# A change to a kernel

A Trainium2 kernel in Tile. Each change is traced through the code before it is run; then its result is given, and at the end why.

## The inputs

From the reference program:

~~~python
kernel_name = 'mk_pixart_seq_d4_seqx_r8_29a4b3'
~~~

The reference program's inputs, by name, type and shape:

~~~text
x: float32 [128, 64, 128]
ctx_1024: float32 [128, 64, 128]
cond_1024: float32 [128, 128]
L0_xcond_Wq: float32 [128, 128]
L0_xcond_bq: float32 [128]
L0_xcond_Wkv: float32 [128, 256]
L0_xcond_bkv: float32 [256]
L0_xcond_Wp: float32 [128, 128]
L0_xcond_bp: float32 [128]
L0_xcond_Wss_q: float32 [128, 256]
L0_xcond_bss_q: float32 [256]
L0_xcond_Wss_kv: float32 [128, 256]
L0_xcond_bss_kv: float32 [256]
L1_xcond_W_mod: float32 [128, 768]
L1_xcond_b_mod: float32 [768]
L1_xcond_W_qkv: float32 [128, 384]
L1_xcond_b_qkv: float32 [384]
L1_xcond_W_proj: float32 [128, 128]
L1_xcond_b_proj: float32 [128]
L1_xcond_W_qc: float32 [128, 128]
L1_xcond_b_qc: float32 [128]
L1_xcond_W_kvc: float32 [128, 256]
L1_xcond_b_kvc: float32 [256]
L1_xcond_W_cproj: float32 [128, 128]
L1_xcond_b_cproj: float32 [128]
L1_xcond_W_mlp1: float32 [128, 512]
L1_xcond_b_mlp1: float32 [512]
L1_xcond_W_mlp2: float32 [512, 128]
L1_xcond_b_mlp2: float32 [128]
L2_xcond_w_ada: float32 [128, 1152]
L2_xcond_b_ada: float32 [1152]
L2_xcond_w_qkv: float32 [128, 384]
L2_xcond_b_qkv: float32 [384]
L2_xcond_w_so: float32 [128, 128]
L2_xcond_b_so: float32 [128]
L2_xcond_w_q: float32 [128, 128]
L2_xcond_b_q: float32 [128]
L2_xcond_w_kv: float32 [128, 256]
L2_xcond_b_kv: float32 [256]
L2_xcond_w_co: float32 [128, 128]
L2_xcond_b_co: float32 [128]
L2_xcond_w_m1: float32 [128, 1024]
L2_xcond_b_m1: float32 [1024]
L2_xcond_w_m2: float32 [512, 128]
L2_xcond_b_m2: float32 [128]
L3_xcond_adaln_w: float32 [128, 768]
L3_xcond_adaln_b: float32 [768]
L3_xcond_qkv_w: float32 [128, 384]
L3_xcond_qkv_b: float32 [384]
L3_xcond_sa_proj_w: float32 [128, 128]
L3_xcond_sa_proj_b: float32 [128]
L3_xcond_q_w: float32 [128, 128]
L3_xcond_q_b: float32 [128]
L3_xcond_kv_w: float32 [128, 256]
L3_xcond_kv_b: float32 [256]
L3_xcond_ca_proj_w: float32 [128, 128]
L3_xcond_ca_proj_b: float32 [128]
L3_xcond_fc1_w: float32 [128, 512]
L3_xcond_fc1_b: float32 [512]
L3_xcond_fc2_w: float32 [512, 128]
L3_xcond_fc2_b: float32 [128]
~~~

## The kernel

This version passes the check below. Parts that the changes do not touch are left out, as marked.

~~~python
import math
import random
from contextlib import ExitStack
import concourse.bass as bass
import concourse.tile as tile
from concourse import mybir
from concourse.masks import make_identity
from concourse._compat import with_exitstack
F32 = mybir.dt.float32
AF = mybir.ActivationFunctionType
ALU = mybir.AluOpType
AX = mybir.AxisListType
P = 128
B, S, D = 128, 64, 128
NH, HD = 16, 8
NG = 4
CB = 8
T = CB * S
NCHUNK = B // CB
NT = T // P
NPAIR = CB // 2
N_ATTN = 7
TOPK = 16
MLP = 512
LANES = 8
NJ = MLP // P
TRIES = 48
NSOME = 30
NQBD, NPROB, NVAL = 3, 8, 4
SCALE = 1.0 / math.sqrt(HD)
REC_HI, REC_LO = 2.0**64, 2.0**-100
GONE = -(2.0**126)
BIASES = [
    ("L0_xcond_bss_q", 2), ("L0_xcond_bss_kv", 2), ("L1_xcond_b_mod", 6),
    ("L2_xcond_b_ada", 9), ("L3_xcond_adaln_b", 6),
    ("L0_xcond_bq", 1), ("L0_xcond_bkv", 2), ("L0_xcond_bp", 1),
    ("L1_xcond_b_qkv", 3), ("L1_xcond_b_proj", 1), ("L1_xcond_b_qc", 1),
    ("L1_xcond_b_kvc", 2), ("L1_xcond_b_cproj", 1), ("L1_xcond_b_mlp1", 4), ("L1_xcond_b_mlp2", 1),
    ("L2_xcond_b_qkv", 3), ("L2_xcond_b_so", 1), ("L2_xcond_b_q", 1),
    ("L2_xcond_b_kv", 2), ("L2_xcond_b_co", 1), ("L2_xcond_b_m1", 8), ("L2_xcond_b_m2", 1),
    ("L3_xcond_qkv_b", 3), ("L3_xcond_sa_proj_b", 1), ("L3_xcond_q_b", 1),
    ("L3_xcond_kv_b", 2), ("L3_xcond_ca_proj_b", 1), ("L3_xcond_fc1_b", 4), ("L3_xcond_fc2_b", 1),
]
NBIAS = sum(n for _, n in BIASES)
CONDS = [
    ("L0q", "L0_xcond_Wss_q", "L0_xcond_bss_q", "scale shift"),
    ("L0kv", "L0_xcond_Wss_kv", "L0_xcond_bss_kv", "scale shift"),
    ("L1", "L1_xcond_W_mod", "L1_xcond_b_mod", "shift scale gate shift scale gate"),
    ("L2", "L2_xcond_w_ada", "L2_xcond_b_ada", "shift scale gate shift scale gate shift scale half"),
    ("L3", "L3_xcond_adaln_w", "L3_xcond_adaln_b", "shift scale gate shift scale gate"),
]
WEIGHTS = [
# ... lines 53 to 63 left out
MIXED = {
# ... lines 65 to 68 left out
PLAIN = [
# ... lines 70 to 73 left out
GATES = [
# ... lines 75 to 82 left out
PE, DVE, ACT, POOL, SP = "PE", "DVE", "ACT", "POOL", "SP"
class Planned:
    def __init__(self, make, kind, turn):
        self.make, self.kind, self.turn = make, kind, turn
        self.real, self.writer, self.readers, self.ops, self.end = None, None, [], [], 0.0
        self.taken = False
    def __call__(self):
        if self.real is None:
            self.real = self.make()
        return self.real
class Operation:
    def __init__(self, engine, cost, latency, tiles, needs, give, bulk, table, small, within):
        self.engine, self.cost, self.latency = engine, cost, latency
        self.tiles, self.needs, self.give, self.bulk = tiles, needs, give, bulk
        self.table, self.small, self.within = table, small, within
        self.end, self.after = None, []
        self.missing = sum(d.end is None for d in needs)
        self.ready = 0.0
        for d in needs:
            d.after.append(self)
            if d.end is not None:
                self.ready = max(self.ready, d.end + (Plan.HOP if d.engine != engine else 0.0))
class Plan:
    SPARE = 4
    HOP = 150.0
    SWITCH = 1300.0
    IDLE = 1000.0
    SHAPE = 95.0
    BLOCK = 256
    FETCH = 3400.0
    def __init__(self, tc, slots, warm, seed):
        self.tc, self.last, self.warm, self.random = tc, {}, warm, random.Random(seed)
        self.size = slots
        self.free = {kind: [(0.0, k) for k in range(n)] for kind, n in slots.items()}
        self.made, self.next_turn = {}, {}
        self.engine_free = dict.fromkeys((PE, DVE, ACT, POOL, SP), 0.0)
        self.ops = None
        self.table = None
        self.small, self.blocks = 0, [(k, -self.FETCH) for k in range(0, self.BLOCK, 32)]
    def tile(self, make, kind, bufs=None):
        if kind not in self.free:
            self.free[kind] = [(0.0, k) for k in range(bufs)]
        turn = None
        if bufs is not None:
            turn = self.made.get(kind, 0)
            self.made[kind] = turn + 1
        return Planned(make, kind, turn)
    def kept(self, real):
        t = Planned(None, None, None)
        t.real, t.taken = real, True
        return t
    def op(self, engine, cost, outs, ins, give, latency=0.0, bulk=False, table=None, small=0, within=False):
        tiles = list(dict.fromkeys([*outs, *ins]))
        needs = {}
        for t in tiles:
            if t.writer is not None:
                needs[t.writer] = True
        for t in outs:
            needs.update(dict.fromkeys(t.readers))
        o = Operation(engine, cost * self.random.uniform(0.99, 1.01), latency, tiles, needs, give, bulk, table, small, within)
        for t in outs:
            t.writer, t.readers = o, []
        for t in ins:
            if t not in outs:
                t.readers.append(o)
        for t in tiles:
            t.ops.append(o)
        self.ops.append(o)
    def start(self, o, first=True):
        at = self.engine_free[o.engine]
# ... lines 153 to 156 left out
        at = max(at, o.ready)
# ... lines 158 to 169 left out
                if len(self.free[kind]) < len(tiles) + (0 if first or kind != "some" else self.SPARE):
# ... lines 171 to 180 left out
        return at
    def late(self, o, at, keep=False):
        total = 0.0
        for k, (used, asked) in enumerate(self.blocks):
            waits, n = 0.0, o.small
            while used + n >= self.BLOCK:
                n -= self.BLOCK - used
                there = at + waits + o.cost * (1 - n / o.small)
                waits += max(0.0, asked + self.FETCH - there)
                used, asked = 0, max(there, asked + self.FETCH)
# ... lines 191 to 194 left out
    PSUM = ("mm", "ps", "po")
    def led(self, p, seen, want):
        if p.end is not None or p in seen:
            return True
        if not all(self.led(d, seen, want) for d in p.needs):
            return False
        seen.add(p)
        for t in p.tiles:
            if not t.taken and t not in want.setdefault(t.kind, []):
                want[t.kind].append(t)
        return True
    def give_out(self, o, at):
        idle, fresh = at - self.engine_free[o.engine], None
        for t in [t for tiles in o.want.values() for t in tiles]:
            if not t.taken:
                t.taken = True
                slots = self.free[t.kind]
                empty, t.slot = min(slots)
                slots.remove(min(slots))
                if o.engine == PE and t.kind in self.PSUM:
                    idle, fresh = min(idle, at - empty), fresh or t
                if t.turn is not None:
                    self.next_turn[t.kind] = t.turn + 1
                if self.tc is not None:
                    t()
        if self.tc is not None:
            if fresh and idle > self.IDLE:
                self.in_turn(lambda: self.warm(fresh(), idle / 2))
            self.in_turn(o.give)
        self.table = o.table or self.table
        if o.engine == PE:
            self.small = o.small
            if o.small:
                self.late(o, at, True)
        self.engine_free[o.engine] = at + o.cost
        o.end = at + o.cost + o.latency
        for d in o.after:
            d.missing -= 1
            d.ready = max(d.ready, o.end + (self.HOP if d.engine != o.engine else 0.0))
        for t in o.tiles:
            t.end = max(t.end, o.end)
            if t.kind is not None and all(p.end is not None for p in t.ops):
                self.free[t.kind].append((t.end + self.HOP, t.slot))
    def in_turn(self, give):
        traced = self.tc.nc.cur_bb.bb.instructions
        n = len(traced)
        give()
        behind = mybir.DependencyInfo(mybir.DependencyClass.NoSync, mybir.DependencyReason.DATA)
        for i in self.tc.nc.cur_bb.bb.instructions[n:]:
            if i.engine in self.last:
                self.tc.add_manual_dep(i, self.last[i.engine], behind, reason="in turn")
            self.last[i.engine] = i.name
    WINDOW, AHEAD = 80, 40
    def run(self, lanes, count, ahead=()):
        todo = [[] for _ in lanes] + [[(-1, o) for o in ahead]]
        chunk = 0
        while True:
            for n, write in enumerate(lanes):
                if len(todo[n]) <= self.AHEAD and chunk < count:
                    self.ops = []
                    write(chunk)
                    todo[n] += [(chunk, o) for o in self.ops]
                    chunk += 1
            best = None
            oldest = min((ops[0][0] for ops in todo[: len(lanes)] if ops), default=None)
            for n, ops in enumerate(todo):
                for i, (c, o) in enumerate(ops[: self.WINDOW]):
                    if o.missing or best and max(o.ready, self.engine_free[o.engine]) > best[0][0]:
                        continue
                    at = self.start(o, c == oldest or o.within)
                    if at is not None and (best is None or (at, o.bulk, c >= 0, i, c) < best[0]):
                        best = (at, o.bulk, c >= 0, i, c), n, i, o
            if best is None:
                return math.inf if any(todo) else max(self.engine_free.values())
            (at, *_), n, i, o = best
            del todo[n][i]
            self.give_out(o, at)
@with_exitstack
def kernel_body(ctx: ExitStack, tc: tile.TileContext, ins: dict, out: bass.AP, nchunk: int = NCHUNK):
    nc = tc.nc
    const = ctx.enter_context(tc.tile_pool(name="const", bufs=1))
    ps_mm = ctx.enter_context(tc.tile_pool(name="ps_mm", bufs=3, space=bass.MemoryType.PSUM))
    ps_s = ctx.enter_context(tc.tile_pool(name="ps_s", bufs=2, space=bass.MemoryType.PSUM))
    ps_o = ctx.enter_context(tc.tile_pool(name="ps_o", bufs=1, space=bass.MemoryType.PSUM))
    def mm_tile(name):
        return ps_mm.tile([P, T], F32, tag="mm", name=name)
    def mixed(to, of):
        nc.vector.tensor_copy(
            to.rearrange("p (g d h) -> p g h d", g=NG, h=4), of.rearrange("p (g h d) -> p g h d", g=NG, h=4)
        )
    ident = const.tile([P, P], F32, name="ident")
    make_identity(nc, ident)
    ones = const.tile([P, P], F32, name="ones")
    nc.gpsimd.memset(ones, 1.0)
    minus_half = const.tile([P, NT], F32, name="minus_half")
    nc.gpsimd.memset(minus_half, -0.5)
    cond_in = const.tile([P, D], F32, name="cond_in")
    bias_in = const.tile([NBIAS, P], F32, name="bias_in")
    bias = const.tile([P, NBIAS], F32, name="bias")
    mixed_bias = const.tile([P, NBIAS], F32, name="mixed_bias")
    bm1h = const.tile([P, NJ], F32, name="bm1h")
    scT = const.tile([P, B], F32, name="scT")
    dram = ctx.enter_context(tc.tile_pool(name="dram", bufs=1, space=bass.MemoryType.DRAM))
    gates_dram = [dram.tile([B, 2, D], F32, name=f"gates{n}") for n in range(len(GATES))]
    mods, W, plain, col, at = {}, {}, {}, {}, 0
    for name, n in BIASES:
        col[name] = at
        at += n
    for key, _, _, kinds in CONDS:
        for i, kind in enumerate(kinds.split()):
            if kind in ("scale", "shift"):
                mods[key, i] = const.tile([P, B], F32, name=f"mod_{key}_{i}")
    for name, k, n in WEIGHTS:
        W[name] = const.tile([P, n] if k == 1 else [P, k, n], F32, name=f"w_{name}")
    for name, *_ in PLAIN:
        plain[name] = const.tile([P, D], F32, name=f"plain_{name}")
    def bvec(name, i=0):
        return bias[:, col[name] + i : col[name] + i + 1]
    def bmix(name):
        return mixed_bias[:, col[name] : col[name] + 1]
    def prepare(plan, ready, all_of_it, vblocks, queries, pool):
        plan.ops = []
        op = plan.op
        def clear(kind, cost, give):
            t = plan.tile(lambda: None, kind)
            op(POOL, cost, [t], [], lambda: give(t.slot))
            return t
        def clear_values(k):
            nc.gpsimd.memset(vblocks[k], 0.0)
            for b in range(2):
                nc.gpsimd.memset(vblocks[k][b * S : (b + 1) * S, :, :, b, HD : HD + 1], 1.0)
        cleared = [clear("qbd", 1800, lambda k: nc.gpsimd.memset(queries[k], 0.0)) for _ in range(plan.size["qbd"])]
        cleared += [clear("values", 1500, clear_values) for _ in range(plan.size["values"])]
        if not all_of_it:
            op(SP, 1, ready, cleared, lambda: None)
            return plan.ops
        def scratch(width):
            t = plan.tile(lambda: pool[t.slot][:, :width], "some")
            return t
        def mm(name):
            return plan.tile(lambda: mm_tile(name), "mm")
        ci, bi, th, mb, ph, biases = plan.kept(True), plan.kept(True), scratch(D), scratch(P), mm("ph"), plan.kept(True)
        op(SP, 500, [ci], [], lambda: nc.sync.dma_start(out=cond_in, in_=ins["cond_1024"]), 2000)
        op(SP, 500, [bi], [], lambda: nc.sync.dma_start(out=bias_in, in_=ins["biases"]), 2000)
        op(DVE, 290, [mb], [bi], lambda: mixed(mb()[:NBIAS], bias_in))
        def turn_biases():
            nc.tensor.transpose(ph()[:, :NBIAS], bias_in, ident[:NBIAS, :NBIAS])
            nc.tensor.transpose(ph()[:, P : P + NBIAS], mb()[:NBIAS], ident[:NBIAS, :NBIAS])
        def keep_biases():
            nc.vector.tensor_copy(bias, ph()[:, :NBIAS])
            nc.vector.tensor_copy(mixed_bias, ph()[:, P : P + NBIAS])
            at = col["L2_xcond_b_m1"]
            nc.vector.tensor_scalar(bm1h, bias[:, at : at + NJ], 0.5, None, ALU.mult)
        op(PE, 400, [ph], [bi, mb], turn_biases)
        op(DVE, 600, [biases], [ph], keep_biases)
        pc = mm("pc")
        op(ACT, 320, [th], [ci], lambda: nc.scalar.activation(th(), cond_in, AF.Tanh, scale=0.5))
        def silu():
            nc.vector.scalar_tensor_tensor(th(), th(), 1.0, cond_in, ALU.add, ALU.mult)
            nc.vector.tensor_scalar_mul(th(), th(), 0.5)
        op(DVE, 520, [th], [th, ci], silu)
        op(PE, 220, [pc], [th], lambda: nc.tensor.transpose(pc()[:, :P], th(), ident))
        sc = plan.kept(True)
        op(DVE, 290, [sc], [pc], lambda: nc.vector.tensor_copy(scT, pc()[:, :P]))
        def spread_bias(p, bname, i, start):
            r = col[bname] + i
            nc.tensor.matmul(p, lhsT=ident[:NBIAS, r : r + 1].to_broadcast([NBIAS, P]), rhs=bias_in, start=start, stop=True)
        def added(p, w, b, bv):
            if w is not None:
                nc.tensor.matmul(p, lhsT=bvec(*bv).to_broadcast([P, P]), rhs=W[w], start=True, stop=False)
            spread_bias(p, b, 0, w is None)
        for layer in range(4):
# ... lines 367 to 381 left out
                    def products(p=p, cw=cw, those=those):
                        for i, _ in those:
                            nc.tensor.matmul(
                                p()[:, i * P : (i + 1) * P], lhsT=cw()[:, i * P : (i + 1) * P], rhs=scT, start=True, stop=True
                            )
                    def keep(p=p, those=those, key=key, i0=i0, bname=bname):
                        for i, kind in those:
                            b, one = bvec(bname, i0 + i), (1.0, ALU.add) if kind == "scale" else (None,)
                            nc.vector.tensor_scalar(mods[key, i0 + i], p()[:, i * P : (i + 1) * P], b, one[0], ALU.add, *one[1:])
# ... lines 391 to 407 left out
                    def order(raw=raw, name=name, m=m):
                        for i in range(0, m, P):
                            mixed(W[name][:, i : i + P], raw()[:, i : i + P])
# ... lines 411 to 419 left out
            for name, w, b, bv in PLAIN:
                if name.startswith(of):
                    p, done = mm("pb"), plan.kept(True)
                    op(PE, 450, [p], [ready_w[w], bi, biases], lambda p=p, w=w, b=b, bv=bv: added(p()[:, :D], w, b, bv), bulk=late)
                    op(ACT, 300, [done], [p], lambda p=p, name=name: nc.scalar.copy(plain[name], p()[:, :D]), bulk=late)
                    parts.append(done)
            for n, (key, i, w, b, bv) in enumerate(GATES):
                if key != of:
                    continue
                bname, kinds = next((bname, kinds.split()) for k, _, bname, kinds in CONDS if k == key)
                cw, g, p, done = weights[key, i - i % 4], scratch(2 * D), mm("pg"), plan.kept(True)
                def products(cw=cw, i=i, p=p, bname=bname, w=w, b=b, bv=bv):
                    nc.tensor.matmul(
                        p()[:, :D], lhsT=scT, rhs=cw()[:, i % 4 * P : (i % 4 + 1) * P], start=True, stop=False
                    )
                    spread_bias(p()[:, :D], bname, i, False)
                    added(p()[:, D : 2 * D], w, b, bv)
                def keep(g=g, p=p, half=kinds[i] == "half"):
                    nc.vector.tensor_copy(g()[:, :D], p()[:, :D])
                    nc.vector.tensor_tensor(g()[:, D:], g()[:, :D], p()[:, D : 2 * D], ALU.mult)
                    if half:
                        nc.vector.tensor_scalar_mul(g()[:, :D], g()[:, :D], 0.5)
                op(PE, 900, [p], [cw, sc, bi, biases, *([ready_w[w]] if w else [])], products, bulk=late)
                op(DVE, 600, [g], [p], keep, bulk=late)
                op(SP, 400, [done], [g], lambda n=n, g=g: nc.sync.dma_start(
                    out=gates_dram[n].rearrange("b k d -> b (k d)"), in_=g()
                ), 2500, bulk=late)
                parts.append(done)
            op(SP, 1, [ready[layer]], parts, lambda: None)
        return plan.ops
    x_flat = ins["x"].rearrange("b s d -> (b s) d")
    c_flat = ins["ctx_1024"].rearrange("b s d -> (b s) d")
    o_flat = out.rearrange("b s d -> (b s) d")
    def by_batch(m, c):
        return m[:, c * CB : (c + 1) * CB].unsqueeze(2).to_broadcast([P, CB, S])
    def b3(t):
        return t.rearrange("p (b s) -> p b s", b=CB)
    HW = HD + 1
    def lane(n, plan, work, safe, acc, ready, vblocks, queries, pool):
        op, layer = plan.op, [0]
        def wop(engine, cost, outs, takes, *rest, **how):
            op(engine, cost, outs, [*takes, ready[layer[0]]], *rest, **how)
        def sb(shape, tag, bufs=1):
            name = f"{tag}{n}"
            return plan.tile(lambda: work.tile(shape, F32, tag=name, name=name, bufs=bufs), name, bufs)
        def mm(name):
            return plan.tile(lambda: mm_tile(name), "mm")
        def shared(shape, tag):
            return plan.tile(lambda: work.tile(shape, F32, tag=tag, name=tag, bufs=plan.size[tag]), tag)
        def some(shape):
            def make():
                a = pool[t.slot]
                return a.rearrange("p (a b) -> p a b", a=shape[1]) if len(shape) == 3 else (
                    a.rearrange("p (a b c) -> p a b c", a=shape[1], b=shape[2]) if len(shape) == 4 else a
                )
            t = plan.tile(make, "some")
            return t
        if not safe:
            sums = [plan.kept(a) for a in acc]
        def load(src, c, tag=None, behind=()):
            t = sb([P, NT, D], "x") if tag == "x" else some([P, NT, D])
            op(SP, 900, [t], behind, lambda: nc.sync.dma_start(
                out=t(), in_=src[c * T : (c + 1) * T, :].rearrange("(t p) d -> p t d", p=P)
            ), 4000)
            return t
        def flip(x, name):
            p = mm(name)
            def turn():
                for t in range(NT):
                    nc.tensor.transpose(p()[:, t * P : (t + 1) * P], x()[:, t, :], ident)
            op(PE, 460, [p], [x], turn)
            return p
        def moments(x):
            parts = sb([P, NT, 3], "parts")
            def stats():
                for t in range(0, NT, 2):
                    nc.vector.bn_stats(
                        parts()[:, t : t + 2, :].rearrange("p t k -> p (t k)"),
                        x()[:, t : t + 2, :].rearrange("p t d -> p d t"),
                    )
            op(DVE, 740, [parts], [x], stats)
            return parts
# ... lines 502 to 508 left out
            def norm():
                for t in range(NT):
                    nc.vector.tensor_scalar(
                        xn()[:, t, :], x()[:, t, :], mv()[:, t, 1:2], rstd()[:, t : t + 1], ALU.subtract, ALU.mult
                    )
            op(DVE, 1480, [xn], [x, mv, rstd], norm)
            return flip(xn, "pn")
        def modulate(h, pn, scale, shift, c):
            wop(DVE, 690, [h], [pn], lambda: nc.vector.tensor_tensor(b3(h()), b3(pn()), by_batch(scale, c), ALU.mult))
            op(POOL, 1080, [h], [h], lambda: nc.gpsimd.tensor_tensor(b3(h()), b3(h()), by_batch(shift, c), ALU.add))
        def ln(x, eps, scale=None, shift=None, c=None):
            mv = moments(x)
            pn = normal(x, mv, eps)
            h = some([P, T])
            if scale is None:
                op(ACT, 585, [h], [pn], lambda: nc.scalar.copy(h(), pn()))
            else:
                modulate(h, pn, scale, shift, c)
            return h, mv
        def attention(hq, hkv, wq, bq, wk, wv, topk=False):
            taken = plan.kept(True)
            pk = mm("pk")
            wop(PE, 865, [pk], [hkv], lambda: nc.tensor.matmul(pk(), lhsT=wk, rhs=hkv(), start=True, stop=True))
            kT = some([P, T])
            op(ACT, 585, [kT], [pk], lambda: nc.scalar.copy(kT(), pk()))
            pq, qbd = mm("pq"), plan.tile(lambda: queries[qbd.slot], "qbd")
            wop(PE, 865, [pq, qbd, taken], [hq], lambda: nc.tensor.matmul(pq(), lhsT=wq, rhs=hq(), start=True, stop=True))
            qT = some([P, T])
            op(ACT, 590, [qT, qbd], [pq], lambda: nc.scalar.activation(qT(), pq(), AF.Identity, bias=bq))
            def spread():
                for j in range(4):
                    nc.sync.dma_start(out=qbd()[j::4, j, :], in_=qT()[j::4, :])
            op(SP, 2900, [qbd], [qT], spread, 2500)
            pv = mm("pv")
            vbuf = plan.tile(lambda: vblocks[vbuf.slot], "values")
            def values():
                for m in range(NPAIR):
                    cols = slice(m * P, (m + 1) * P)
                    nc.tensor.matmul(pv()[:, cols], lhsT=hkv()[:, cols], rhs=wv, start=True, stop=True)
            wop(PE, 900, [pv, vbuf], [hkv, taken], values)
            def keep():
                for b in range(2):
                    rows = slice(b * S, (b + 1) * S)
                    nc.scalar.copy(
                        vbuf()[rows, :, :, b, 0:HD],
                        pv()[rows].rearrange("p (m h d) -> p m h d", m=NPAIR, d=HD),
                    )
            op(ACT, 1200, [vbuf], [pv], keep)
            on = some([P, 2, 2, D])
            recs = sb([P, 2, NH, 2], "rec", 2)
            if topk and not safe:
                counts = sb([P, 8], "counts")
            def probs():
                return [shared([P, 2, 2, 4, S], "prob") for _ in range(2)]
            def weigh(quad):
                pscs = [plan.tile(lambda: ps_s.tile([P, 2, 2, 4 * S], F32, tag="ps", name="ps"), "ps") for _ in range(2)]
                def scores():
                    for u in range(2):
                        for b in range(2):
                            for g in range(NG):
                                bb = quad * 4 + u * 2 + b
                                rows, cols = slice(32 * g, 32 * g + 32), slice(bb * S, (bb + 1) * S)
                                nc.tensor.matmul(
                                    pscs[g // 2]()[b * S : (b + 1) * S, g % 2, u].rearrange("p (h q) -> p h q", h=4),
                                    lhsT=kT()[rows, cols],
                                    rhs=qbd()[rows, :, cols],
                                    start=True,
                                    stop=True,
                                )
                prs = probs()
                op(PE, 1050, [*pscs, *prs, taken], [kT, qbd], scores, small=64)
                for psc, pr in zip(pscs, prs):
                    op(ACT, 1020, [pr], [psc], lambda pr=pr, psc=psc: nc.scalar.activation(
                        pr().rearrange("p g u h q -> p (g u h q)"), psc().rearrange("p g u c -> p (g u c)"),
                        AF.Exp, scale=SCALE,
                    ), table="exp")
                return prs
            def weigh_rows(i, prs):
                quad, gp = divmod(i, 2)
                psc = plan.tile(lambda: ps_s.tile([P, 2, 2, 2, 2, S], F32, tag="ps", name="ps"), "ps")
                def scores():
# ... lines 590 to 606 left out
                for half in range(2):
                    ex = some([P, 8, S])
                    def s8(half=half):
                        return psc().rearrange("p g u k b s -> p (g u k b) s")[:, 8 * half : 8 * half + 8]
                    if topk:
# ... lines 612 to 619 left out
                if topk:
                    ws = []
                    for half, ex in enumerate(exs):
# ... lines 623 to 625 left out
                            def take(ex=ex, w=w, m1=m1, m2=m2, j0=j0):
                                rows = range(j0, j0 + 2)
                                for j in rows:
                                    nc.vector.max(m1()[:, j, :], ex()[:, j, :])
                                for j in rows:
                                    nc.vector.match_replace(w()[:, j, :], m1()[:, j, :], ex()[:, j, :], GONE)
                                for j in rows:
                                    nc.vector.max(m2()[:, j, :], w()[:, j, :])
                                for j in rows if safe else ():
                                    nc.vector.match_replace(w()[:, j, :], m2()[:, j, :], w()[:, j, :], GONE)
# ... lines 636 to 640 left out
                        else:
                            op(DVE, 808, [w, counts], [ex, m2], lambda ex=ex, m2=m2, w=w, k=2 * i + half: (
                                nc.vector.scalar_tensor_tensor(
                                    w(), ex(), 1.0, m2()[:, :, 7:8].to_broadcast([P, 8, S]), ALU.mult, ALU.is_ge,
                                    accum_out=counts()[:, k : k + 1],
                                )
                            ))
                        ws.append(w)
                for half, ex in enumerate(exs):
                    op(ACT, 630, [ex], [ex], lambda ex=ex: nc.scalar.activation(ex(), ex(), AF.Exp, scale=SCALE), table="exp")
                    if topk:
                        w = ws[half]
                        if safe:
                            op(DVE, 690, [ex], [ex, w], lambda ex=ex, w=w: nc.vector.scalar_tensor_tensor(
                                ex(), w(), GONE, ex(), ALU.is_equal, ALU.mult
                            ))
                        else:
                            op(POOL, 1310, [ex], [ex, w], lambda ex=ex, w=w: nc.gpsimd.tensor_tensor(
                                ex(), ex(), w(), ALU.mult
                            ))
                for half, ex in enumerate(exs):
                    ppt = mm("ppt")
                    def turn(ppt=ppt, ex=ex):
                        for k in range(4):
                            nc.tensor.transpose(
                                ppt()[:, k * P : (k + 1) * P],
                                ex()[:, 2 * k : 2 * k + 2, :].rearrange("p b s -> p (b s)"), ident,
                            )
                    op(PE, 460, [ppt], [ex], turn)
                    def back(ppt=ppt, half=half):
                        pr8 = pr().rearrange("p g u (k e) q -> p (g u k) (e q)", e=2)
                        nc.scalar.copy(pr8[:, 4 * half : 4 * half + 4], ppt().rearrange("p (k q) -> p k q", k=4))
                    op(ACT, 600, [pr], [ppt], back)
            def gather(quad, prs):
                po = plan.tile(lambda: ps_o.tile([P, NH, 2, HW], F32, tag="po", name="po"), "po")
                def weighted():
                    for gp in range(2):
                        for gi in range(2):
                            for j in range(4):
                                for part in range(4):
                                    u, half = divmod(part, 2)
                                    h = 4 * (2 * gp + gi) + j
                                    nc.tensor.matmul(
                                        po()[32 * part : 32 * part + 32, h].rearrange("p b w -> p (b w)"),
                                        lhsT=prs[gp]()[:, gi, u, j, 32 * half : 32 * half + 32],
                                        rhs=vbuf()[:, 2 * quad + u, h].rearrange("p b w -> p (b w)"),
                                        start=True,
                                        stop=True,
                                    )
                op(PE, 1202, [po], [*prs, vbuf], weighted, small=256, within=True)
                op(DVE, 350, [recs], [po], lambda: nc.vector.reciprocal(
                    recs()[:, quad].unsqueeze(3), po()[:, :, :, HD : HD + 1]
                ))
                op(DVE, 420, [on], [po, recs], lambda: nc.vector.tensor_tensor(
                    on()[:, quad].rearrange("p b (h d) -> p h b d", d=HD),
                    po()[:, :, :, 0:HD],
                    recs()[:, quad].unsqueeze(3).to_broadcast([P, NH, 2, HD]),
                    ALU.mult,
                ))
            for quad in range(2):
                if topk or safe:
                    prs = probs()
                    for gp in range(2):
                        weigh_rows(2 * quad + gp, prs)
                else:
                    prs = weigh(quad)
                gather(quad, prs)
            if not safe:
                def watch():
                    r = recs().rearrange("p v h b -> p (v h b)")
                    nc.gpsimd.tensor_scalar(fits, r, REC_LO, None, ALU.is_ge)
                    nc.gpsimd.tensor_tensor(acc[0], acc[0], r, ALU.add)
                    nc.gpsimd.tensor_tensor(acc[1], acc[1], fits, ALU.add)
                op(POOL, 1080, sums[:2], [recs], watch)
                if topk:
                    op(POOL, 320, [sums[2]], [counts], lambda: nc.gpsimd.tensor_tensor(
                        acc[2], acc[2], counts(), ALU.add
                    ))
            pot = mm("pot")
            def turn():
                pot5 = pot().rearrange("p (v u b q) -> p v b u q", v=2, u=2, b=2)
                for quad in range(2):
                    for b in range(2):
                        nc.tensor.transpose(pot5[:, quad, b], on()[:, quad, b, :], ident)
            op(PE, 460, [pot], [on], turn)
            oT, oT.behind = some([P, T]), recs
            op(ACT, 585, [oT], [pot], lambda: nc.scalar.copy(oT(), pot()))
            return oT
        def by_token(n, part, c, behind):
            g = some([P, NT, D])
            def fetch():
                for e in range(2):
                    rows = gates_dram[n][c * CB + e : (c + 1) * CB : 2, part, :]
                    nc.sync.dma_start(
                        out=g()[e * S : (e + 1) * S], in_=rows.unsqueeze(0).to_broadcast([S, NT, D])
                    )
            wop(SP, 1300, [g], behind, fetch, 2500)
            return g
        def add(x, gate, c, parts):
            if isinstance(gate, str):
                wop(POOL, 1310, [x], [x], lambda: nc.gpsimd.tensor_tensor(
                    x(), x(), plain[gate].unsqueeze(1).to_broadcast([P, NT, D]), ALU.add
                ), bulk=True)
            else:
                g = by_token(gate, 1, c, [parts])
                op(POOL, 1310, [x], [x, g], lambda: nc.gpsimd.tensor_tensor(x(), x(), g(), ALU.add), bulk=True)
        def residual(py, x, gate, c, behind):
            if isinstance(gate, str):
                op(DVE, 690, [x], [x, py], lambda: nc.vector.tensor_tensor(x(), v3(py()), x(), ALU.add))
            else:
                g = by_token(gate, 0, c, [behind])
                y = some([P, NT, D])
                op(DVE, 690, [y], [py, g], lambda: nc.vector.tensor_tensor(y(), v3(py()), g(), ALU.mult))
                op(POOL, 1310, [x], [x, y], lambda: nc.gpsimd.tensor_tensor(x(), x(), y(), ALU.add))
        def v3(p):
            return p.rearrange("p (t d) -> p t d", t=NT)
        def project(oT, w, x, gate, c):
            py = mm("py")
            def product():
                for t in range(NT):
                    cols = slice(t * P, (t + 1) * P)
                    nc.tensor.matmul(py()[:, cols], lhsT=oT()[:, cols], rhs=w, start=True, stop=True)
            wop(PE, 900, [py], [oT], product)
            residual(py, x, gate, c, oT.behind)
        def mlp_out(gs, w2, x, gate, c):
            py = mm("py")
            def sum_up():
                for t in range(NT):
                    cols = slice(t * P, (t + 1) * P)
                    for j in range(NJ):
                        nc.tensor.matmul(
                            py()[:, cols], lhsT=gs[j // 2]()[:, j % 2, cols], rhs=w2[:, j, :], start=(j == 0), stop=(j == NJ - 1)
                        )
            wop(PE, 3570, [py], gs, sum_up)
            residual(py, x, gate, c, gs[1])
        def product(w, j, h, name, *takes):
            p = mm(name)
            wop(PE, 865, [p, *takes], [h], lambda: nc.tensor.matmul(
                p(), lhsT=w[:, j * P : (j + 1) * P], rhs=h(), start=True, stop=True
            ))
            return p
        def gelu_mlp(h, w1, b1, w2, x, gate, c):
            gs = [shared([P, NJ // 2, T], "prob") for _ in range(2)]
            def part(j):
                ph = product(w1, j, h, "ph", *([] if j else gs))
                op(ACT, 690, [gs[j // 2]], [ph], lambda: nc.scalar.activation(
                    gs[j // 2]()[:, j % 2, :], ph(), AF.Gelu_apprx_tanh, bias=bvec(b1, j)
                ), table="gelu")
            for j in range(NJ):
                part(j)
            mlp_out(gs, w2, x, gate, c)
        def swiglu_mlp(h, w1, b1, w2, x, gate, c):
            gs = [shared([P, NJ // 2, T], "prob") for _ in range(2)]
            def part(j):
                pa = product(w1, j, h, "pa", *([] if j else gs))
                z, w = some([P, T]), some([P, T])
                op(ACT, 690, [z], [pa], lambda: nc.scalar.activation(z(), pa(), AF.Identity, bias=bvec(b1, j)))
                op(ACT, 690, [w], [pa], lambda: nc.scalar.activation(
                    w(), pa(), AF.Tanh, bias=bm1h[:, j : j + 1], scale=0.5
                ))
                op(DVE, 740, [z], [w, z], lambda: nc.vector.scalar_tensor_tensor(z(), w(), 1.0, z(), ALU.add, ALU.mult))
                pg = product(w1, NJ + j, h, "pg")
                op(DVE, 740, [gs[j // 2]], [pg, z], lambda: nc.vector.scalar_tensor_tensor(
                    gs[j // 2]()[:, j % 2, :], pg(), bvec(b1, NJ + j), z(), ALU.add, ALU.mult
                ))
# ... lines 806 to 808 left out
        def chunk(c):
            def qkv(w, b):
                w = W[w]
                return w[:, 0:D], bmix(b), w[:, D : 2 * D], w[:, 2 * D : 3 * D]
            def q_kv(wq, bq, wkv):
                w = W[wkv]
                return W[wq], bmix(bq), w[:, 0:D], w[:, D : 2 * D]
            x = load(x_flat, c, "x")
            def scaled(key, scale, shift):
                return mods[key, scale], mods[key, shift], c
            def context(behind, eps=None, *scaled):
                ct, ck = load(c_flat, c, behind=behind), some([P, T])
                pn = flip(ct, "pc") if eps is None else normal(ct, moments(ct), eps)
                if scaled:
                    modulate(ck, pn, *scaled)
                else:
                    op(ACT, 585, [ck], [pn], lambda: nc.scalar.copy(ck(), pn()))
                return ck
# ... lines 827 to 856 left out
            project(o, W["L2_xcond_w_co"], x, 3, c)
            h, mv = ln(x, 1e-6, *scaled("L2", 7, 6))
            add(x, 4, c, mv)
            swiglu_mlp(h, W["L2_xcond_w_m1"], "L2_xcond_b_m1", W["L2_xcond_w_m2"], x, 4, c)
            layer[0] = 3
            h, mv = ln(x, 1e-6, *scaled("L3", 1, 0))
            add(x, 5, c, mv)
            o = attention(h, h, *qkv("L3_xcond_qkv_w", "L3_xcond_qkv_b"))
            project(o, W["L3_xcond_sa_proj_w"], x, 5, c)
            ck = context([o.behind])
            h, mv = ln(x, 1e-6)
            add(x, "L3c", c, mv)
            o = attention(h, ck, *q_kv("L3_xcond_q_w", "L3_xcond_q_b", "L3_xcond_kv_w"))
            project(o, W["L3_xcond_ca_proj_w"], x, "L3c", c)
            h, mv = ln(x, 1e-6, *scaled("L3", 4, 3))
            add(x, 6, c, mv)
            gelu_mlp(h, W["L3_xcond_fc1_w"], "L3_xcond_fc1_b", W["L3_xcond_fc2_w"], x, 6, c)
            op(SP, 100, [], [x], lambda: nc.sync.dma_start(
                out=o_flat[c * T : (c + 1) * T, :].rearrange("(t p) d -> p t d", p=P), in_=x()
            ), 4000)
        return chunk
    def network(lanes, safe, acc=None):
        def warm(tile, ns):
            axes = " ".join("abcde"[: len(tile.shape) - 1])
            flat = tile.rearrange(f"p {axes} -> p ({axes})")
            columns = int(ns / 1.7)
            while columns > 0:
                n = min(columns, flat.shape[1], 512)
                nc.tensor.matmul(flat[:, :n], lhsT=ident, rhs=ident[:, 0:1].to_broadcast([P, n]), start=True, stop=True)
                columns -= n
        slots = {"mm": 3, "ps": 2, "po": 1, "qbd": 1 if safe else NQBD, "prob": 2 if safe else NPROB,
                 "values": 1 if safe else NVAL, "some": 10 if safe else NSOME}
        def planned(seed, tc=None, work=None, *tiles):
            plan = Plan(tc, slots, warm, seed)
            tiles, ready = tiles or (None, None, None), [plan.kept(True) for _ in range(4)]
            ahead = prepare(plan, ready, not safe, *tiles)
            return plan.run([lane(n, plan, work, safe, acc, ready, *tiles) for n in range(min(lanes, nchunk))], nchunk, ahead)
        seed = 0 if safe else min(range(TRIES), key=planned)
        with tc.tile_pool(name=f"work{int(safe)}", bufs=1) as work:
            vblocks = []
            for k in range(slots["values"]):
                v = work.tile([P, NPAIR, NH, 2, HW], F32, tag=f"vbuf{k}", name=f"vbuf{k}", bufs=1)
                vblocks.append(v)
            queries = []
            for k in range(slots["qbd"]):
                q = work.tile([P, 4, T], F32, tag=f"qbd{k}", name=f"qbd{k}", bufs=1)
                queries.append(q)
            pool = [work.tile([P, T], F32, tag=f"some{k}", name=f"some{k}", bufs=1) for k in range(slots["some"])]
            assert planned(seed, tc, work, vblocks, queries, pool) < math.inf
    acc = [const.tile([P, m], F32, name=k) for k, m in (("recsum", 4 * NH), ("fitting", 4 * NH), ("taken", 8))]
    fits = const.tile([P, 4 * NH], F32, name="fits")
    for a in acc:
        nc.gpsimd.memset(a, 0.0)
    network(LANES, False, acc)
    ok = const.tile([P, 8 * NH + 8], F32, name="ok")
    nc.vector.tensor_scalar(ok[:, 0 : 4 * NH], acc[0], REC_HI, None, ALU.is_le)
    nc.vector.tensor_scalar(ok[:, 4 * NH : 8 * NH], acc[1], float(N_ATTN * nchunk), None, ALU.is_equal)
    nc.vector.tensor_scalar(ok[:, 8 * NH :], acc[2], float(8 * TOPK * nchunk), None, ALU.is_equal)
    ok1 = const.tile([P, 1], F32, name="ok1")
    nc.vector.tensor_reduce(ok1, ok, AX.X, ALU.min)
    pok = mm_tile("pok")
    nc.tensor.matmul(pok[0:1, 0:1], lhsT=ok1, rhs=ones[:, 0:1], start=True, stop=True)
    n_ok = const.tile([1, 1], mybir.dt.int32, name="n_ok")
    nc.vector.tensor_copy(n_ok, pok[0:1, 0:1])
# ... lines 921 to 923 left out
def kernel(**inputs):
# ... lines 925 to 934 left out
    for name, a in host.items():
        a = _np.ascontiguousarray(a)
        arrays[f"in_{name}_dram"] = a
        args[name] = nc.dram_tensor(
            f"in_{name}_dram", a.shape, _mybir.dt.from_np(a.dtype), kind="ExternalInput"
        ).ap()
    out = nc.dram_tensor("out_0_dram", (B, S, D), F32, kind="ExternalOutput").ap()
# ... lines 942 to 946 left out
~~~

## The check

Each version is built for the chip and then run in the instruction-level simulator with its race detector on. The run must end, and the outputs must be finite and agree with the reference within bounds. A version can fail by a data race, a semaphore race, a deadlock, NaN or inf, wrong values, a read of memory that it has not written, or a refusal by the build. The simulator fills memory that was never written with NaN and refuses most reads of bytes that still belong to an earlier tile. Tile gives a tile its slot at its first write; tiles of one tag take their slots in the order in which the code first writes them, while other ready work may be reordered; a deadlock over slots is found when the kernel is built.

## Change 1, to the kernel above

~~~diff
--- before.py
+++ after.py
@@ -24,7 +24,7 @@
 MLP = 512
 LANES = 8
 NJ = MLP // P
-TRIES = 48
+TRIES = 2
 NSOME = 30
 NQBD, NPROB, NVAL = 3, 8, 4
 SCALE = 1.0 / math.sqrt(HD)
@@ -312,7 +312,7 @@
         return bias[:, col[name] + i : col[name] + i + 1]
     def bmix(name):
         return mixed_bias[:, col[name] : col[name] + 1]
-    def prepare(plan, ready, all_of_it, vblocks, queries, pool):
+    def prepare(plan, ready, all_of_it, vblocks, queries, pool, spills):
         plan.ops = []
         op = plan.op
         def clear(kind, cost, give):
@@ -322,7 +322,7 @@
         def clear_values(k):
             nc.gpsimd.memset(vblocks[k], 0.0)
             for b in range(2):
-                nc.gpsimd.memset(vblocks[k][b * S : (b + 1) * S, :, :, b, HD : HD + 1], 1.0)
+                nc.gpsimd.memset(vblocks[k][b * S : (b + 1) * S, :, :, 2 * HD + b : 2 * HD + b + 1], 1.0)
         cleared = [clear("qbd", 1800, lambda k: nc.gpsimd.memset(queries[k], 0.0)) for _ in range(plan.size["qbd"])]
         cleared += [clear("values", 1500, clear_values) for _ in range(plan.size["values"])]
         if not all_of_it:
@@ -454,8 +454,8 @@
         return m[:, c * CB : (c + 1) * CB].unsqueeze(2).to_broadcast([P, CB, S])
     def b3(t):
         return t.rearrange("p (b s) -> p b s", b=CB)
-    HW = HD + 1
-    def lane(n, plan, work, safe, acc, ready, vblocks, queries, pool):
+    VW = 2 * HD + 2
+    def lane(n, plan, work, safe, acc, ready, vblocks, queries, pool, spills):
         op, layer = plan.op, [0]
         def wop(engine, cost, outs, takes, *rest, **how):
             op(engine, cost, outs, [*takes, ready[layer[0]]], *rest, **how)
@@ -550,12 +550,12 @@
                 for b in range(2):
                     rows = slice(b * S, (b + 1) * S)
                     nc.scalar.copy(
-                        vbuf()[rows, :, :, b, 0:HD],
+                        vbuf()[rows, :, :, 0 : 2 * HD].rearrange("p m h (d b) -> p m h d b", b=2)[:, :, :, :, b],
                         pv()[rows].rearrange("p (m h d) -> p m h d", m=NPAIR, d=HD),
                     )
             op(ACT, 1200, [vbuf], [pv], keep)
-            on = some([P, 2, 2, D])
-            recs = sb([P, 2, NH, 2], "rec", 2)
+            recs = sb([P, T // HD], "rec", 2)
+            spill = plan.tile(lambda: spills[spill.slot], "spill")
             if topk and not safe:
                 counts = sb([P, 8], "counts")
             def probs():
@@ -672,31 +672,27 @@
                         nc.scalar.copy(pr8[:, 4 * half : 4 * half + 4], ppt().rearrange("p (k q) -> p k q", k=4))
                     op(ACT, 600, [pr], [ppt], back)
             def gather(quad, prs):
-                po = plan.tile(lambda: ps_o.tile([P, NH, 2, HW], F32, tag="po", name="po"), "po")
+                po = plan.tile(lambda: ps_o.tile([P, NG, 2, S], F32, tag="po", name="po"), "po")
                 def weighted():
                     for gp in range(2):
                         for gi in range(2):
-                            for j in range(4):
-                                for part in range(4):
-                                    u, half = divmod(part, 2)
-                                    h = 4 * (2 * gp + gi) + j
+                            for u in range(2):
+                                for j in range(4):
+                                    g = 2 * gp + gi
                                     nc.tensor.matmul(
-                                        po()[32 * part : 32 * part + 32, h].rearrange("p b w -> p (b w)"),
-                                        lhsT=prs[gp]()[:, gi, u, j, 32 * half : 32 * half + 32],
-                                        rhs=vbuf()[:, 2 * quad + u, h].rearrange("p b w -> p (b w)"),
+                                        po()[32 * j : 32 * j + VW, g, u],
+                                        lhsT=vbuf()[:, 2 * quad + u, 4 * g + j],
+                                        rhs=prs[gp]()[:, gi, u, j],
                                         start=True,
                                         stop=True,
                                     )
-                op(PE, 1202, [po], [*prs, vbuf], weighted, small=256, within=True)
-                op(DVE, 350, [recs], [po], lambda: nc.vector.reciprocal(
-                    recs()[:, quad].unsqueeze(3), po()[:, :, :, HD : HD + 1]
-                ))
-                op(DVE, 420, [on], [po, recs], lambda: nc.vector.tensor_tensor(
-                    on()[:, quad].rearrange("p b (h d) -> p h b d", d=HD),
-                    po()[:, :, :, 0:HD],
-                    recs()[:, quad].unsqueeze(3).to_broadcast([P, NH, 2, HD]),
-                    ALU.mult,
-                ))
+                op(PE, 1000, [po], [*prs, vbuf], weighted, small=128, within=True)
+                pe = some([P, T])
+                op(ACT, 585, [pe], [po], lambda: nc.scalar.copy(pe(), po().rearrange("p g u q -> p (g u q)")))
+                op(SP, 500, [parts[quad]], [pe, spill], lambda: nc.sync.dma_start(
+                    out=spill()[0][:, :, quad].rearrange("g p e -> p g e"), in_=pe().rearrange("p (g e) -> p g e", g=NG)
+                ), 2500)
+            parts = [plan.kept(True), plan.kept(True)]
             for quad in range(2):
                 if topk or safe:
                     prs = probs()
@@ -705,26 +701,37 @@
                 else:
                     prs = weigh(quad)
                 gather(quad, prs)
+            cs = sb([P, T // HD], "sums")
+            def by_head():
+                return spill()[0].rearrange("g (j r) v e -> (g j) (r v e)", r=32)
+            op(SP, 450, [cs], [spill, *parts], lambda: nc.sync.dma_start(
+                out=cs(), in_=by_head()[:, HD * T : (HD + 1) * T].rearrange("h (c k) -> h c k", k=S)
+            ), 2200)
+            oT = some([P, T])
+            op(SP, 450, [oT], [spill, *parts], lambda: nc.sync.dma_start(
+                out=oT(), in_=by_head()[:, : HD * T].rearrange("h (d t) -> h d t", t=T)
+            ), 2500)
+            op(DVE, 650, [recs], [cs], lambda: nc.vector.reciprocal(recs(), cs()))
+            back = plan.kept(True)
+            op(SP, 450, [back], [spill, recs], lambda: nc.sync.dma_start(
+                out=spill()[1].rearrange("h (c k) -> (h c) k", k=S), in_=recs()
+            ), 2200)
+            rb = some([P, T])
+            op(SP, 450, [rb], [spill, back], lambda: nc.sync.dma_start(
+                out=rb(), in_=spill()[1].unsqueeze(1).to_broadcast([NH, HD, T])
+            ), 2500)
+            op(POOL, 1290, [oT], [oT, rb], lambda: nc.gpsimd.tensor_tensor(oT(), oT(), rb(), ALU.mult))
+            oT.behind = recs
             if not safe:
                 def watch():
-                    r = recs().rearrange("p v h b -> p (v h b)")
-                    nc.gpsimd.tensor_scalar(fits, r, REC_LO, None, ALU.is_ge)
-                    nc.gpsimd.tensor_tensor(acc[0], acc[0], r, ALU.add)
+                    nc.gpsimd.tensor_scalar(fits, recs(), REC_LO, None, ALU.is_ge)
+                    nc.gpsimd.tensor_tensor(acc[0], acc[0], recs(), ALU.add)
                     nc.gpsimd.tensor_tensor(acc[1], acc[1], fits, ALU.add)
                 op(POOL, 1080, sums[:2], [recs], watch)
                 if topk:
                     op(POOL, 320, [sums[2]], [counts], lambda: nc.gpsimd.tensor_tensor(
                         acc[2], acc[2], counts(), ALU.add
                     ))
-            pot = mm("pot")
-            def turn():
-                pot5 = pot().rearrange("p (v u b q) -> p v b u q", v=2, u=2, b=2)
-                for quad in range(2):
-                    for b in range(2):
-                        nc.tensor.transpose(pot5[:, quad, b], on()[:, quad, b, :], ident)
-            op(PE, 460, [pot], [on], turn)
-            oT, oT.behind = some([P, T]), recs
-            op(ACT, 585, [oT], [pot], lambda: nc.scalar.copy(oT(), pot()))
             return oT
         def by_token(n, part, c, behind):
             g = some([P, NT, D])
@@ -757,9 +764,10 @@
         def project(oT, w, x, gate, c):
             py = mm("py")
             def product():
+                oT4 = oT().rearrange("p (b t q) -> p t b q", b=2, t=NT)
                 for t in range(NT):
                     cols = slice(t * P, (t + 1) * P)
-                    nc.tensor.matmul(py()[:, cols], lhsT=oT()[:, cols], rhs=w, start=True, stop=True)
+                    nc.tensor.matmul(py()[:, cols], lhsT=oT4[:, t], rhs=w, start=True, stop=True)
             wop(PE, 900, [py], [oT], product)
             residual(py, x, gate, c, oT.behind)
         def mlp_out(gs, w2, x, gate, c):
@@ -885,24 +893,31 @@
                 nc.tensor.matmul(flat[:, :n], lhsT=ident, rhs=ident[:, 0:1].to_broadcast([P, n]), start=True, stop=True)
                 columns -= n
         slots = {"mm": 3, "ps": 2, "po": 1, "qbd": 1 if safe else NQBD, "prob": 2 if safe else NPROB,
-                 "values": 1 if safe else NVAL, "some": 10 if safe else NSOME}
+                 "values": 1 if safe else NVAL, "some": 10 if safe else NSOME, "spill": 1 if safe else LANES}
         def planned(seed, tc=None, work=None, *tiles):
             plan = Plan(tc, slots, warm, seed)
-            tiles, ready = tiles or (None, None, None), [plan.kept(True) for _ in range(4)]
+            tiles, ready = tiles or (None,) * 4, [plan.kept(True) for _ in range(4)]
             ahead = prepare(plan, ready, not safe, *tiles)
             return plan.run([lane(n, plan, work, safe, acc, ready, *tiles) for n in range(min(lanes, nchunk))], nchunk, ahead)
         seed = 0 if safe else min(range(TRIES), key=planned)
         with tc.tile_pool(name=f"work{int(safe)}", bufs=1) as work:
             vblocks = []
             for k in range(slots["values"]):
-                v = work.tile([P, NPAIR, NH, 2, HW], F32, tag=f"vbuf{k}", name=f"vbuf{k}", bufs=1)
+                v = work.tile([P, NPAIR, NH, VW], F32, tag=f"vbuf{k}", name=f"vbuf{k}", bufs=1)
                 vblocks.append(v)
             queries = []
             for k in range(slots["qbd"]):
                 q = work.tile([P, 4, T], F32, tag=f"qbd{k}", name=f"qbd{k}", bufs=1)
                 queries.append(q)
             pool = [work.tile([P, T], F32, tag=f"some{k}", name=f"some{k}", bufs=1) for k in range(slots["some"])]
-            assert planned(seed, tc, work, vblocks, queries, pool) < math.inf
+            spills = [
+                (
+                    dram.tile([NG, P, 2, P], F32, name=f"spill{int(safe)}_{k}"),
+                    dram.tile([NH, T], F32, name=f"spillrec{int(safe)}_{k}"),
+                )
+                for k in range(slots["spill"])
+            ]
+            assert planned(seed, tc, work, vblocks, queries, pool, spills) < math.inf
     acc = [const.tile([P, m], F32, name=k) for k, m in (("recsum", 4 * NH), ("fitting", 4 * NH), ("taken", 8))]
     fits = const.tile([P, 4 * NH], F32, name="fits")
     for a in acc:
~~~

### Trace

1. Hunks, in order.
   - `TRIES` goes from 48 to 2, so fewer seeds are planned.
   - `prepare` takes `spills`. The ones in a value block move to column `2 * HD + b`.
   - `HW` goes and `VW = 18` comes; `lane` takes `spills`.
   - `keep` interleaves the two batches as `(d b)`. `on` is removed. `recs` becomes [128, 64], and `spill` is a planned DRAM slot.
   - `gather`: `po` is [128, 4, 2, 64], values become stationary and probabilities moving. An ACT copy fills `pe`, and a DMA writes it to `spill()[0]`.
   - New after the quads: loads of `cs` and `oT`, a reciprocal, a store to and reload from `spill()[1]`, and a Pool multiply. The `pot` transposes and their copy go.
   - `project` reads `oT4[:, t]`.
   - `slots` gains "spill", and the tiles `spills` are made.

2. TRIES. `min(range(TRIES), key=planned)` picks seed 0 or 1. The plan orders work, gives out slots and adds `warm` products. The removed tries carry no data, and the assertion still checks that the plan is finite.

3. Value block. A row of batch b has d at column 2d+b and a one at 16+b; all else is zero from `nc.gpsimd.memset(vblocks[k], 0.0)`. For b=1 the copy fills columns 1, 3, ..., 15 and the one is in column 17. Source and destination are both [64, 4, 16, 8]. Later copies touch columns 0 to 15 only, so zeros and ones survive reuse. The buffer stays at 4·16·18·4 = 4608 bytes per partition.

4. Products in `gather`. `lhsT=vbuf()[:, 2 * quad + u, 4 * g + j]` is [128, 18] and `rhs=prs[gp]()[:, gi, u, j]` is [128, 64], so the output is 18 partitions by 64 columns, from partition 32j. First trip (g=0, u=0, j=0): partitions 0–17, columns 0–63. A middle trip (g=1, u=1, j=2): partitions 64–81, columns 192–255. Last (g=3, u=1, j=3): partitions 96–113, columns 448–511. The tile is 4·2·64·4 = 2048 bytes, one bank. Each start partition is legal. Every product has `start=True`, and nothing accumulates, so cleared bits lose no sum.

5. Is all of `po` written before it is read? The union over the 32 products is partitions 0–17, 32–49, 64–81 and 96–113, all 512 columns. Partitions 18–31, 50–63, 82–95 and 114–127 get no data. The reader is `nc.scalar.copy(pe(), po().rearrange("p g u q -> p (g u q)"))`, over all 128 partitions, so 56 partitions are read that this tile's products never wrote.

6. Could the hardware's quadrant behaviour fill them? The Trainium skill's PSUM page says that a matmul sets the written bits on the whole quadrant but leaves the data of the inactive partitions untouched. The bits give no values.

7. Could `warm` fill them? It writes `flat[:, :n]` on 128 partitions, but only under `if fresh and idle > self.IDLE`, and n covers 512 columns only after a long enough idle time. It is a filler for some tiles, not for each `po`. There are two `po` tiles per attention, seven attentions per chunk and 16 chunks, so 224 in one run of the network; the one before, sharing the single slot, does not lend its data to the next. On its first use the untouched part is NaN, and later it is still NaN, or another tile's where `warm` had filled an earlier `po`. The old code wrote all four 32-partition parts for every head and read just those columns, so this gap is new.

8. Does the garbage reach the result if reading were tolerated? `by_head()` gives each head 32 rows of 256 elements. `[:, : HD * T]` is 4096 elements, rows 0–15; the sums are elements 4096–4607, rows 16 and 17. Rows 18–31 go to DRAM and are not fetched. The final values would stay clean, but the ACT read itself remains.

9. Layout. Row 2d+b then (quad, u, q) gives per d the order (b, quad, u, q), 512 elements. `oT` partition 8h+d fits h=4g+j. `rearrange("p (b t q) -> p t b q", b=2, t=NT)` selects t=2·quad+u, and its 128 columns are b then q, the token order of `x`. Correct, as are the projection rows.

10. Reciprocals. `cs` is [128, 64] with partition 8h+c holding elements 64c..64c+63. `recs` goes back through `"h (c k) -> (h c) k"` to [16, 512], and `rb` repeats each head 8 times: 16·8·512 = 128·512. The counts match. The DMA pairs [128, 512] with [16, 8, 512]; the printed lines do not show whether the builder minds, so no verdict rests there.

11. DRAM ordering. The two stores write disjoint `quad` slices; `cs` and `oT` list `*parts`, and `rb` lists `back`. The DMA page's warning that one queue does not order completion applies, but these are Tile DRAM tiles, whose tracked accesses carry the waits. A `spill` slot is freed after all its operations, and reuse of the same DRAM tile is tracked too. Eight slots serve eight lanes, so no lane waits for a slot for ever.

12. Engines and space. The Pool multiply has only SBUF operands; ACT reads PSUM legally. `watch` uses [128, 64] throughout, matching `acc`. New per lane is 256 bytes of "sums", 2 KiB over eight lanes. The total depends on left-out lines. Parts of `weigh_rows`, `start` and `chunk` are left out too.

13. Weighing. The layout algebra, spill lifetimes and the bank size close. One fault stands: a 128-partition copy of a PSUM tile of which only 72 partitions are written, met at the first `gather` that `warm` has not filled and recurring on any schedule. The forecast is a refused read of unwritten or stale PSUM. NaN on the way is the second possibility, and a tolerant simulator would leave correct values.

Verdict before the run: it reads memory that it has not written, or goes out of bounds (chance of passing: 20 in 100).

### Result

The version was refused by the build.

~~~text
AssertionError: matmul: the stationary operand (lhsT) lowers to [[512, 128], [256, 2], [1, 64]], which must be a [K, M] pattern with exactly one free dimension (got 3 dims including the partition dim); slice or rearrange lhsT so its free dims merge (the compiler back end: "RHS AP can only have one free dimension")
  line 271, in run: self.give_out(o, at)
  line 223, in give_out: self.in_turn(o.give)
  line 241, in in_turn: give()
  line 770, in product: nc.tensor.matmul(py()[:, cols], lhsT=oT4[:, t], rhs=w, start=True, stop=True)
~~~

## Trying a fix

The message refuses the stationary operand of line 770, `lhsT=oT4[:, t]`. Change 1 set it off in `project`: `oT` now holds columns as (b, t, q), so one t selects two batches 256 elements apart with 64 contiguous elements each, hence `[[512, 128], [256, 2], [1, 64]]`. Step 9 checked the order, not this shape. A repair must give the stationary operand one free dimension yet keep token rows. One product per batch does so: 64 columns of `oT`, output partitions 64b to 64b+63, no extra tile or copy. No other printed stationary operand has two free dimensions. The refusal also hid step 5's gap: `pe`'s copy reads 56 unwritten partitions of `po`. One full-bank product before the 32 supplies finite values there.

~~~diff
--- before.py
+++ after.py
@@ -675,4 +675,8 @@
                 po = plan.tile(lambda: ps_o.tile([P, NG, 2, S], F32, tag="po", name="po"), "po")
                 def weighted():
+                    nc.tensor.matmul(
+                        po().rearrange("p g u q -> p (g u q)"), lhsT=ident, rhs=ident[:, 0:1].to_broadcast([P, T]),
+                        start=True, stop=True,
+                    )
                     for gp in range(2):
                         for gi in range(2):
@@ -768,5 +772,8 @@
                 for t in range(NT):
                     cols = slice(t * P, (t + 1) * P)
-                    nc.tensor.matmul(py()[:, cols], lhsT=oT4[:, t], rhs=w, start=True, stop=True)
+                    for b in range(2):
+                        nc.tensor.matmul(
+                            py()[b * S : (b + 1) * S, cols], lhsT=oT4[:, t, b], rhs=w, start=True, stop=True
+                        )
             wop(PE, 900, [py], [oT], product)
             residual(py, x, gate, c, oT.behind)
~~~

Each projection operand becomes [128, 64] with unit step, and its two outputs start at partitions 0 and 64, as `scores` already does. The filling product has the form used in `warm`, fits one bank, and comes before the products that overwrite their own rows; all take 128 input rows, so queue order suffices. The patch needs no tile. The risks left are SBUF space after the added `sums` tiles, and the DMAs through DRAM, not yet run. Chance of passing: 77 in 100.

The patched version passed the check.

The run confirms that the version with both hunks builds and passes the check, in the simulator and not on a chip. The `lhsT` hunk cures the fault for the check; the filling product was not tested alone, so the need for it is not proven. The patch gives up four projection products for eight and adds one per `po`. The Pool multiply could instead write a second tile in token order.

## Why change 1 failed

The rule comes from the message: a stationary operand has one free dimension. Two free dimensions, each with a count above one, merge only where the outer step equals the inner step times the inner count, and here a run of 64 meets a step of 256, for every `t`. Before the change the stationary operand was `oT()[:, cols]`, one contiguous run of 128, because the `pot` transposes had already put the columns in token order.

On a chip. The build refuses this version, so no program exists and nothing reaches a chip.

The trace in hindsight. Step 9 went wrong. It worked out that `oT4[:, t]` holds "b then q" and closed with "Correct, as are the projection rows", testing only the token order. That the build accepts such a view as `lhsT` was assumed. Writing its steps down would have shown the second free dimension. The kernel's own view with two free dimensions, `qbd()[rows, :, cols]`, stands as `rhs`. Step 12 checked operands for Pool and ACT but not this new one for PE. Step 13's "The layout algebra, spill lifetimes and the bank size close" repeated the omission, and its "One fault stands" was false: the operand of `project` was a second one, and the build refused it first.

Step 5's gap is real in the printed code wherever `warm` has not filled the tile, but the build ended first, so the failure that step 13 forecast from it was never run. The patched version does not have the gap: its product over all 512 columns gives every partition of `po` a finite value before the 32 products. As step 8 found, the rows outside the 72 written partitions go to DRAM and are not fetched, so these values do not reach the result.

To carry over. When a change puts a rearranged or sliced view in `lhsT`, write out its [step, count] pairs and check that all free dimensions merge into one, separately from checking that the element order is right.
